# A change to a kernel

A Trainium2 kernel in raw Bass. Each change is traced through the code before it is run; then its result is given, and at the end why.

## The inputs

The reference program's inputs, by name, type and shape:

~~~text
x: float32 [4, 256, 256]
ctx_512: float32 [4, 256, 64]
L0_xattn_W0: float32 [8, 64, 32]
L0_xattn_a_self0: float32 [8, 32]
L0_xattn_a_neigh0: float32 [8, 32]
L0_xattn_b0: float32 [8, 32]
L0_xattn_W1: float32 [8, 256, 32]
L0_xattn_a_self1: float32 [8, 32]
L0_xattn_a_neigh1: float32 [8, 32]
L0_xattn_b1: float32 [8, 32]
L0_ffn_w_router: float32 [256, 8]
L0_ffn_w_gate: float32 [8, 256, 512]
L0_ffn_w_up: float32 [8, 256, 512]
L0_ffn_w_down: float32 [8, 512, 256]
L1_xattn_Wq: float32 [64, 64]
L1_xattn_Wk: float32 [64, 64]
L1_xattn_gamma_raw: float32 []
L1_ffn_ln1_w: float32 [256]
L1_ffn_ln2_w: float32 [256]
L1_ffn_Wq: float32 [256, 4096]
L1_ffn_Wk: float32 [256, 512]
L1_ffn_Wv: float32 [256, 512]
L1_ffn_Wo: float32 [4096, 256]
L1_ffn_Wr: float32 [256, 32]
L1_ffn_expert_bias: float32 [32]
L1_ffn_Wg: float32 [32, 256, 128]
L1_ffn_Wu: float32 [32, 256, 128]
L1_ffn_Wd: float32 [32, 128, 256]
L1_ffn_Wsg: float32 [256, 128]
L1_ffn_Wsu: float32 [256, 128]
L1_ffn_Wsd: float32 [128, 256]
~~~

## The kernel

This version passes the check below. Parts that the changes do not touch are left out, as marked.

~~~python
from contextlib import ExitStack
import numpy as np
import concourse.bass as bass
from concourse import mybir
P = 128
B, N, D = 4, 256, 256
T = B * N // P
NT = N // P
HC = D // P
FC = 64
GH, GO = 8, 32
E0, I0, K0 = 8, 512, 2
E1, I1, K1 = 32, 128, 8
TOPK = int(N * 0.3)
NH, KV, HD = 32, 4, 128
REP = NH // KV
# ... lines 17 to 47 left out
    def link(self, ins):
        self.n += 1
        ins.then_inc(self.sem, 1)
        self.eng.wait_ge(self.sem, self.n)
# ... lines 52 to 65 left out
def build(nc, x, ctxT, W0, W1, a_self0, a_neigh0, a_self1, a_neigh1, b01,
          w_router, w_gate, w_up, w_down, WqT, WkT, gamma, ln1, ln2, Wq, Wk, Wv, Wo, Wr, ebias,
          Wg, Wu, Wd, ident_in, ind_in, rope_q, rope_k, causal_in, before_in, out):
    with ExitStack() as ctx:
        def sb(name, shape, dt=F32):
            return ctx.enter_context(nc.sbuf_tensor(name, shape, dt))
        def sem(name):
            return ctx.enter_context(nc.semaphore(name))
        bank = [ctx.enter_context(nc.psum_tensor(f"bank{i}", [P, 512], F32)) for i in range(8)]
        xs = sb("xs", [P, T, D])
# ... lines 76 to 83 left out
        mv3 = sb("mv3", [P, T, 2])
        sd3 = sb("sd3", [P, 2, T])
        rstd3 = sb("rstd3", [P, 2, T])
        blend = sb("blend", [P, 2, T])
# ... lines 88 to 96 left out
        x3 = sim
# ... lines 98 to 124 left out
        def sb_early(name, shape, dt=F32):
            return early.enter_context(nc.sbuf_tensor(name, shape, dt))
# ... lines 127 to 159 left out
        def sb_sparse(name, shape, dt=F32):
            return sparse.enter_context(nc.sbuf_tensor(name, shape, dt))
# ... lines 162 to 167 left out
        before = sb_sparse("before", [P, P + TILES])
# ... lines 169 to 180 left out
        def sb_parts(name, shape, dt=F32R):
            return parts.enter_context(nc.sbuf_tensor(name, shape, dt))
# ... lines 183 to 196 left out
        gathered.enter_context(nc.sbuf_tensor("first_wo", [P, 2, REP, D], F32))
# ... lines 198 to 217 left out
        S = {n: sem(n) for n in (
            "x_in", "ident_in", "const_in", "gat_in", "gat1_in", "sim_in", "w_all_in", "before_in",
            "zero_out", "xg_in0", "xg_in1", "xg_in2", "y_out0", "y_out1", "y_out2",
            *(f"tok_in{t}" for t in range(T)),
            "att_in", "wqk_in", "wv_in", "wo_in", "moe_in0", "moe_in1",
            "dve_held", "pe_held", "pool_held", "sp_held",
# ... lines 224 to 254 left out
        def starts_in(k, lead):
            r, off = divmod(k + lead, UNITS)
            return r if off == 0 and 1 <= r < ROUNDS else None
        def quad_at(k, lag):
            j, off = divmod(k - lag - 9, QUAD)
            return j if off == 0 and 0 <= j < ALLQ else None
        def round_at(k, lag):
            r, off = divmod(k - lag, UNITS)
# ... lines 263 to 268 left out
        Q_BANK, S_BANK, PT_BANK, O_BANK, W_BANK = bank[0:2], bank[2:4], bank[4], bank[5], bank[6:8]
        BLOCKS = 2 * KV
        BU = 2 * REP
        AU = BLOCKS * BU
        JOBS = REP + 2
        JOB_AT = (-7, -6, -4, -3, -1, 1, 2, 4, 5, 7)
        FIRST, END = JOB_AT[0], AU + 7
        WQK_PARTS = [slice(0, HD)] + [slice(HD + 2 * HD * p, 3 * HD + 2 * HD * p) for p in range(REP // 2)]
        def placed(s, mod):
            if isinstance(s, int) and s < len(EARLY):
                e, half = EARLY[s]
                if e in (0, 3):
                    return half, (gate_0, up_0, down_0)
# ... lines 282 to 316 stand in the diff
            sp.dma_start(w0[:], W0).then_inc(S["gat_in"], 16)
            for j, a in enumerate((a_self0, a_neigh0)):
                sp.dma_start(avec[:, j, :], a.partition_broadcast(P)).then_inc(S["gat_in"], 16)
# ... lines 320 to 322 left out
            for j, a in enumerate((a_self1, a_neigh1)):
# ... lines 324 to 367 left out
            def load_queries(g):
                sp.dma_start(wq_g[:], Wq.rearrange("(c p) n -> p c n", p=P)[
                    :, :, g * REP * HD:(g + 1) * REP * HD]).then_inc(S["wqk_in"], 16)
# ... lines 371 to 389 left out
            sp.wait_ge(S["rows_out"], 16 * K0 * T)
            for j in range(3):
                load_rows(j)
            for j in range(TILES):
# ... lines 394 to 400 stand in the diff
                sp.dma_start(wo_g[:], Wo.rearrange("(g r p) n -> g p r n", g=KV, p=P)[g]).then_inc(S["wo_in"], 16)
            sp.wait_ge(S["tok_in3"], 16 * K0)
            load_output(0)
            for g in range(1, KV):
                if g >= 2:
                    sp.wait_ge(S["wqk_lo"], len(WQK_PARTS) * g)
                    load_queries(g)
                    sp.wait_ge(S["q_ready"], g * JOBS + 1)
                    load_values(g)
                sp.wait_ge(S["wo_lo"], REP // 2 * g)
                load_output(g)
            load_experts(1)
            for half in range(2):
                sp.wait_ge(mix[1]["acc"], 4 * E1 + 2 * half + 2)
                sp.dma_start(out.rearrange("b (u p) c -> p (b u) c", p=P)[:, 4 * half:4 * half + 4],
                             xs[:, 4 * half:4 * half + 4, :]).then_inc(S["out_done"], 16)
            sp.wait_ge(S["out_done"], 32)
        @block.tensor
        def _(pe):
            def similarity():
                pe.wait_ge(S["sim_in"], 48)
                for j in range(2):
                    for half in range(2):
                        pe.matmul(bank[4 + 2 * j + half][0:FC, :], wqk[:, j, :], ctx_all[:, 512 * half:512 * half + 512],
# ... lines 425 to 524 left out
            def turn_norm(which, w=None):
                for t in range(T + 2):
                    if t < T:
                        pe.wait_ge(S["norm_done"], which * T + t + 1)
                        if which * T + t >= 2:
                            pe.wait_ge(S["normT_copied"], which * T + t - 1)
                        for c in range(HC):
                            mm = pe.transpose(bank[t % 2][:, c * P:c * P + P], norm[:, t, c * P:c * P + P], ident[:])
                        mm.then_inc(S["normT_ready"], 1)
                    if w is not None and t >= 2:
                        E = w.shape[2]
                        pe.wait_ge(S["normT_copied"], which * T + t - 1)
                        for c in range(HC):
                            mm = pe.matmul(bank[2][:, (t - 2) * E:(t - 1) * E], actT[:, c, (t - 2) * P:(t - 1) * P],
                                           w[:, c, :], start=c == 0, stop=c == HC - 1)
                if w is not None:
                    mm.then_inc(S["logit_ready"], 1)
            GB, UB, DB = bank[0:2], bank[2:4], bank[4:8]
            def gate_up(s, mod):
# ... lines 544 to 551 stand in the diff
                        pe.wait_ge(S["actT_lo"], 4)
                        pe.wait_ge(S["rexp_done"], 2)
                    if s < 2:
                        pe.wait_ge(S["s_shift"], AU - 1 + s)
# ... lines 556 to 561 left out
                for dst, w in ((GB[mod % 2], gw), (UB[mod % 2], uw)):
                    for c in range(HC):
                        mm = split_product(pe, dst[:], [w[:, j, c, :] for j in range(2)],
# ... lines 565 to 567 left out
            def down(s, mod):
# ... lines 569 to 571 left out
                if isinstance(s, int) and s == 1:
                    pe.wait_ge(S["wo_added"], 2 * BLOCKS)
                if isinstance(s, int) and s == 3:
                    pe.wait_ge(S["rexp_done"], 3)
                if not isinstance(s, int) or s >= 2:
                    pe.wait_ge(m["acc"], s * 2 - 2)
                for j in range(4):
                    mm = split_product(
                        pe, DB[2 * (mod % 2) + j // 2][:, j % 2 * D:j % 2 * D + D],
                        [hidT[:, mod % 2, r, 0, j * P:j * P + P] for r in range(2)],
                        [dw[:, r, 0, :] for r in range(2)], True, True)
                    if j % 2 == 1:
                        mm.then_inc(m["down"], 1)
# ... lines 585 to 591 stand in the diff
                    mm = pe.transpose(turn2_bank(t)[:, c * P:c * P + P], norm2[:, t % 4, c * P:c * P + P], ident[:])
                mm.then_inc(S["norm2T_ready"], 1)
            def logits(half):
# ... lines 595 to 602 stand in the diff
                        mm = pe.matmul(logit_bank(half)[:, j, :], actT[:, c, t * P:t * P + P], wr1[:, c, :],
                                       start=c == 0, stop=c == HC - 1)
                mm.then_inc(S["logit_ready"], 1)
            def mixture():
# ... lines 607 to 613 left out
                for t in range(4, T):
                    turn2(t)
# ... lines 616 to 619 left out
            def rank_slots():
# ... lines 621 to 623 left out
                pe.matmul(bank[3][:, 0:T * E0], before[:, 0:P], marks, start=True, stop=False)
                for d in range(1, T):
                    pe.matmul(bank[3][:, d * E0:T * E0], ones[:], marks[:, 0:(T - d) * E0], start=False, stop=d == T - 1)
                for t in range(T):
                    mm = pe.matmul(bank[3][:, T * E0:(T + 1) * E0], ones[:], chosen[:, t, :], start=t == 0, stop=t == T - 1)
                mm.then_inc(S["count_ready"], 1)
            def sparse_mixture():
# ... lines 631 to 663 left out
                def down(j):
# ... lines 665 to 667 left out
                    for c in range(I0 // P):
                        mm = pe.matmul(YB[j % 2][:, 0:D], hgT[:, j % 2, c, :], flat_w[:, bass.ds(ats[j] + (2 * GU + c * D), D)],
# ... lines 670 to 686 left out
            def symmetric():
                pe.wait_ge(S["sig_kept"], T)
                for t in range(T):
                    b, nt = divmod(t, NT)
                    if t >= 2:
                        pe.wait_ge(S["aT_used"], t - 1)
                    for mt in range(NT):
                        mm = pe.transpose(bank[2 + t % 2][:, mt * P:mt * P + P],
                                          sig[:, b * NT + mt, nt * P:nt * P + P], ident[:])
                    mm.then_inc(S["aT_ready"], 1)
# ... lines 697 to 703 stand in the diff
            def attention():
                def project(n, blk, i):
                    g, half = ORDER[blk]
                    dst = Q_BANK[n % 2]
                    if n >= 2:
                        pe.wait_ge(S["q_taken"], n - 1)
# ... lines 710 to 720 stand in the diff
                            t = 4 * half + j
                            if n == 0 and j == 2:
                                turn_rows_norm(2)
                                turn_rows_norm(3)
                            pe.wait_ge(S["normT_copied"], T + t // 2 * 2 + 2)
                            for c in range(HC):
                                mm = pe.matmul(dst[:, j * HD:j * HD + HD], actT[:, c, t * P:t * P + P], wv_g[:, g % 2, c, :],
# ... lines 728 to 731 left out
                    pe.wait_ge(S["wqk_lo"], len(WQK_PARTS) * g + 1 + i // 2)
                    cols = slice((i - 1) * HD, i * HD)
                    for c in range(HC):
                        mm = split_product(
                            pe, dst[:], [wqk_r[:, g % 2, j, c, cols] for j in range(2)],
                            [actT_r[:, j, c, half * 512:half * 512 + 512] for j in range(2)], c == 0, c == HC - 1)
                    mm.then_inc(S["q_ready"], 1)
                def scores(u):
                    blk, g, half, r, b2 = unit_of(u)
                    b = blk % 2 * 2 + b2
                    if b2 == 0:
                        pe.wait_ge(S["q_rot"], turned(blk, 2 + r) + 1)
# ... lines 744 to 757 left out
                def weigh(u):
                    blk, g, half, r, b2 = unit_of(u)
                    t = NT * (blk % 2 * 2 + b2)
                    pe.wait_ge(S["pT_copied"], u + 1)
                    if u % BU == 0:
                        pe.wait_ge(S["q_taken"], blk * JOBS + 1)
# ... lines 764 to 768 left out
                def project_out(u):
                    blk, g, half, r, b2 = unit_of(u)
                    pe.wait_ge(S["o_copied"], u + 1)
                    if half == 0:
                        pe.wait_ge(S["wo_lo"], REP // 2 * g + 1 + r // 2)
                    if r == 0 and blk >= 1:
                        pe.wait_ge(S["wo_added"], 2 * (blk - 1) + b2 + 1)
                    if r == 0:
                        pe.wait_ge(S["nought_set"], 1)
                        pe.matmul(W_BANK[b2][:], nought[:, 0:P], nought[:], start=True, stop=False)
                    for nt in range(NT):
                        mm = split_product(
                            pe, W_BANK[b2][:, nt * D:nt * D + D],
                            [o_ring[:, u % O_RING, j, nt * P:nt * P + P] for j in range(2)],
                            [wo_r[:, g % 2, j, r, :] for j in range(2)], False, r == REP - 1 and nt == NT - 1)
                    mm.then_inc(S["o_used"], 1)
                for k in range(FIRST, END):
                    if 0 <= k - 2 < AU:
                        turn(k - 2)
                    if 0 <= k + 1 < AU:
# ... lines 789 to 799 stand in the diff
                        gate_up(s, s)
                    if 0 <= k - 3 < AU:
# ... lines 802 to 807 stand in the diff
            turn_norm(0, wr0)
            rank_slots()
            similarity()
            sparse_mixture()
            symmetric()
            for t in range(2):
                turn_rows_norm(t)
# ... lines 815 to 817 left out
        def _(act):
# ... lines 819 to 821 left out
            def graph_attention():
                FEAT, ZB, PTB = bank[0], bank[2:4], bank[4:6]
# ... lines 824 to 864 left out
            def high_parts(e, par):
                m = mix[1]
                act.wait_ge(expert_in[1][par], e * 24 + (48 - 24 * par))
                if isinstance(e, int) and e == 0:
                    act.wait_ge(S["q_ready"], BLOCKS * JOBS)
# ... lines 870 to 876 left out
            def gates(s, mod):
# ... lines 878 to 881 left out
                act.activation(silu[:, mod % 2, :], bank[mod % 2][:], ACT.Silu, scale=m["scale"]).then_inc(m["silu"], 1)
            def mixture():
                last = 2 * mix[1]["E"] - 2
                def body(s, mod):
                    gates(s, mod)
                    if isinstance(s, int) and s == AHEAD:
                        exps_of_logits(1)
                    if mod % 2 == 0 and (not isinstance(s, int) or s < last):
# ... lines 890 to 896 stand in the diff
                               ).then_inc(S["sq_done"], 1)
            def scaled_rows(t):
                act.wait_ge(S["rms_done"], t // 2 + 1)
                if t >= 4:
                    act.wait_ge(S["norm2T_ready"], t - 3)
                act.activation(norm2[:, t % 4, :], xs[:, t, :], ACT.Copy, scale=rms[:, t:t + 1]).then_inc(S["norm2_done"], 1)
            def copy_rows2(t):
# ... lines 904 to 907 left out
                ins.then_inc(S["normT_copied"], 1)
            def exps_of_logits(half):
                act.wait_ge(S["logit_ready"], 2 + half)
                act.activation(route[:, 0, 4 * half:4 * half + 4, :], logit_bank(half), ACT.Exp, scale=-1.0
                               ).then_inc(S["rexp_done"], 1)
            def sparse_mixture():
                GB, XB, HB, YB = bank[0:2], bank[4], bank[5], bank[6:8]
                def copy_rows(j):
# ... lines 916 to 918 left out
                    act.activation(xgT[:, j % 2].rearrange("p c n -> p (c n)"), XB[:, j % 2 * D:j % 2 * D + D], ACT.Copy
# ... lines 920 to 930 left out
                def copy_out(j):
# ... lines 932 to 934 left out
                    act.activation(yg[:, j % 3, :], YB[j % 2][:, 0:D], ACT.Copy).then_inc(S["y_copied"], 1)
# ... lines 936 to 945 left out
            def scaled_copy(which, t, src):
# ... lines 947 to 950 left out
                ins.then_inc(S["normT_copied"], 1)
# ... lines 952 to 961 left out
            def high_weights(g, p):
                if p == 0:
                    act.wait_ge(S["wqk_in"], 32 * g + 32)
                    if g >= 2:
                        act.wait_ge(S["q_ready"], JOBS * (g + 1))
                src = wk_g[:] if p == 0 else wq_g[:, :, 2 * HD * (p - 1):2 * HD * p]
                act.activation(wqk_r[:, g % 2, 0, :, WQK_PARTS[p]], src, ACT.Copy).then_inc(S["wqk_hi"], 1)
            def attention():
                act.wait_ge(S["att_in"], 48)
                def swap_halves(n, blk, i):
# ... lines 972 to 978 left out
                    act.activation(swap[64:P, m % 2, :], Q_BANK[n % 2][0:64, :], ACT.Copy).then_inc(S["q_swapped"], 1)
# ... lines 980 to 1005 left out
                for k in range(FIRST, END):
                    if 0 <= k - 4 < AU:
# ... lines 1008 to 1010 left out
                    if 0 <= k - 2 < AU:
                        copy_T(k - 2)
                    if 0 <= k < AU:
# ... lines 1014 to 1016 left out
                    if (part := wo_part_in(k)) is not None:
                        high_outputs(*part)
                    for t in ROWS_AT.get(k - 1, ()):
# ... lines 1020 to 1035 stand in the diff
                act.activation(gam[:, 1:2], gam[:, 0:1], ACT.Sigmoid).then_inc(S["gam_done"], 1)
                for j in range(2):
                    for half in range(2):
                        act.wait_ge(S["qk_ready"], 2 * j + half + 1)
                        act.activation(qkT[:, j, 512 * half:512 * half + 512], bank[4 + 2 * j + half][0:FC, :], ACT.Copy
                                       ).then_inc(S["qk_copied"], 1)
                for t in range(T):
                    act.wait_ge(S["sim_ready"], t + 1)
                    act.activation(sim[:, t, :], bank[4 + t % 4][:, 0:N], ACT.Copy).then_inc(S["sim_copied"], 1)
                    act.wait_ge(S["sim_copied"], t + 1)
                    act.activation(sig[:, t, :], sim[:, t, :], ACT.Sigmoid, scale=1.0 / 16).then_inc(S["sig_done"], 1)
            act.dma_start(xs[:], x.rearrange("b (u p) c -> p (b u) c", p=P)).then_inc(S["x_in"], 16)
# ... lines 1048 to 1055 left out
            act.activation(route[:, 0, :, 0:E0], route[:, 0, :, 0:E0], ACT.Exp).then_inc(S["rexp_done"], 1)
            for p in range(len(WQK_PARTS)):
# ... lines 1058 to 1060 left out
            for p in range(len(WQK_PARTS)):
# ... lines 1062 to 1073 left out
        def _(pool):
# ... lines 1075 to 1094 left out
            def low_parts(e, par=None):
# ... lines 1096 to 1098 left out
                for j, (w, r) in enumerate(((gate_w[:, par], gate_0[:] if first else gate_r[:, par]),
# ... lines 1100 to 1102 left out
                    pool.tensor_tensor(r[:, 1], w, r[:, 0].bitcast(F32), ALU.subtract).then_inc(m["wlo"], 1)
# ... lines 1104 to 1119 left out
            def low_weights(g, p):
                n = len(WQK_PARTS) * g + p + 1
                src = wk_g[:] if p == 0 else wq_g[:, :, 2 * HD * (p - 1):2 * HD * p]
                pool.wait_ge(S["wqk_hi"], n)
                pool.tensor_tensor(wqk_r[:, g % 2, 1, :, WQK_PARTS[p]], src,
                                   wqk_r[:, g % 2, 0, :, WQK_PARTS[p]].bitcast(F32), ALU.subtract).then_inc(S["wqk_lo"], 1)
            def inverse_rms(p):
                sl = slice(2 * p, 2 * p + 2)
                pool.wait_ge(S["sq_done"], 2 * p + 2)
                pool.tensor_scalar(ms[:, sl], ms[:, sl], EPS, None, ALU.add).then_inc(S["ms_done"], 1)
                pool.wait_ge(S["ms_done"], p + 1)
                pool.tensor_tensor(rms[:, sl], ms[:, sl], minus_half[:], ALU.pow).then_inc(S["rms_done"], 1)
            def low_outputs(g, p):
                pool.wait_ge(S["wo_hi"], REP // 2 * g + p + 1)
                pool.tensor_tensor(wo_r[:, g % 2, 1, 2 * p:2 * p + 2], wo_g[:, 2 * p:2 * p + 2],
                                   wo_r[:, g % 2, 0, 2 * p:2 * p + 2].bitcast(F32), ALU.subtract).then_inc(S["wo_lo"], 1)
# ... lines 1136 to 1152 left out
            def add_second(b, k):
                ts = (NT * b, NT * b + 1)
                done = 2 * NT * (b - 2) + NT * k
                for t in ts:
                    pool.wait_ge(S[f"tok_in{t}"], 16 * K0)
                    pool.tensor_scalar(ytok[:, k, t, :], ytok[:, k, t, :], w_tok[:, k, t:t + 1], None, ALU.mult
                                       ).then_inc(S["rest_scaled"], 1)
                for j, t in enumerate(ts):
                    pool.wait_ge(S["rest_scaled"], done + j + 1)
                    if k == 1:
                        pool.wait_ge(S["rest_added"], done - NT + j + 1)
                    pool.tensor_tensor(xs[:, t, :], xs[:, t, :], ytok[:, k, t, :], ALU.add).then_inc(S["rest_added"], 1)
            def inverse_root(dst, base, src, scale, eps_in, sem, n, m):
                pool.tensor_scalar(base, src, scale, eps_in, ALU.mult, ALU.add).then_inc(S["pow_base"], 1)
                pool.wait_ge(S["pow_base"], n)
                pool.tensor_tensor(dst, base, minus_half[:], ALU.pow).then_inc(sem, 1)
            def inverse_in(b):
# ... lines 1170 to 1172 left out
            def inverse_out(b):
                sl = slice(NT * b, NT * b + NT)
                pool.wait_ge(S["x3_var"], b + 1)
                inverse_root(rstd3[:, 1, sl], sd3[:, 1, sl], mv3[:, sl, 1], 1.0 + EPS, EPS * EPS, S["x3_rms"],
                             3 * (b - 2) + 2, b)
                inverse_root(rstd3[:, 0, sl], sd3[:, 0, sl], mv3[:, sl, 1], 1.0, EPS, S["x3_rms"], 3 * (b - 2) + 3, b)
            def mix_second(b):
                ts = (NT * b, NT * b + 1)
                pool.wait_ge(S["tok_lead"], b - 1)
                for t in ts:
                    pool.tensor_scalar(xs[:, t, :], xs[:, t, :], blend[:, 0, t:t + 1], None, ALU.mult
                                       ).then_inc(S["rest_blent"], 1)
                for j, t in enumerate(ts):
                    pool.wait_ge(S["rest_blent"], NT * (b - 2) + j + 1)
                    ins = pool.tensor_tensor(x3[:, t, :], x3[:, t, :], xs[:, t, :], ALU.add)
                ins.then_inc(S["x3_mixed"], 1)
            def normalise_second(b):
                pool.wait_ge(S["x3_rms"], 2 * (b - 2) + 2)
                for t in (NT * b, NT * b + 1):
                    pool.tensor_scalar(norm_rows(t), x3[:, t, :], mv3[:, t, 0:1], rstd3[:, 1, t:t + 1],
                                       ALU.subtract, ALU.mult).then_inc(S["norm_done"], 1)
            def residual(t):
# ... lines 1195 to 1201 stand in the diff
                pool.tensor_tensor(xs[:, t, :], xs[:, t, :], x3[:, t, :], ALU.add).then_inc(S["x3_added"], 1)
            for par in range(3):
                pool.wait_ge(S[f"y_out{par}"], 16 * len(range(par, TILES, 3)))
            for t in range(T):
                for k in range(K0):
                    pool.indirect_dma_start(
# ... lines 1208 to 1235 stand in the diff
                add_x3(t)
            later_low_parts()
        @block.vector
        def _(dve):
# ... lines 1240 to 1250 left out
            def layer_norm_tile(dst, t, src=xs):
                return dve.tensor_scalar(dst, src[:, t, :], mv[:, t, 0:1], rstd[:, t:t + 1], ALU.subtract, ALU.mult)
            heads = lambda ap: ap.rearrange("p (h o) -> p h o", h=GH)
            def prepare_vectors():
# ... lines 1255 to 1258 left out
                for j, at in enumerate((GH, 0)):
                    chain.link(dve.tensor_tensor(wa_tmp[0:FC, j, :], w0[:], avec[0:FC, j, :], ALU.mult))
                    chain.link(dve.tensor_reduce(wst0[:, at:at + GH], heads(wa_tmp[0:FC, j, :]), X, ALU.add))
# ... lines 1262 to 1271 left out
            def graph_attention():
# ... lines 1273 to 1280 left out
                def prep(r):
# ... lines 1282 to 1284 left out
                    dve.tensor_tensor(st_parts[ROW:, r % 2, :], MISC[ROW:TR, 0:N], st_parts[ROW:, r % 2, :].bitcast(F32),
                                      ALU.subtract).then_inc(S["st_copied"], 1)
# ... lines 1287 to 1317 left out
                def elu(j):
# ... lines 1319 to 1323 left out
                    dst = h1T[:, r, c, :] if r < B else x1T[:, r % 2, c, :]
# ... lines 1325 to 1353 left out
            def router0():
# ... lines 1355 to 1358 left out
                dve.tensor_tensor(R(0), logits, bcast(rcol[:, 0, :], 2, E0), ALU.subtract).then_inc(S["rmax_done"], 1)
                dve.wait_ge(S["rexp_done"], 1)
# ... lines 1361 to 1398 left out
            def router1(half, part):
                ts = slice(4 * half, 4 * half + 4)
                R = lambda j: route[:, j, ts, :]
                if part == 0:
                    dve.wait_ge(S["rexp_done"], 2 + half)
                    chain.link(dve.tensor_scalar(R(0), R(0), 1.0, None, ALU.add))
                    chain.link(dve.reciprocal(R(0), R(0)))
                    chain.link(dve.tensor_tensor(R(1), R(0), bcast(eb[:], 1, T // 2), ALU.add))
                    for t in range(4 * half, 4 * half + 4):
                        ins = dve.max(rtop[:, t, :], route[:, 1, t, :])
                    chain.link(ins)
                    return
                for t in range(4 * half, 4 * half + 4):
                    ins = dve.match_replace(route[:, 2, t, :], rtop[:, t, :], route[:, 1, t, :], -3.0e38)
                chain.link(ins)
                chain.link(dve.tensor_tensor(R(3), R(2), R(1), ALU.not_equal))
                chain.link(dve.tensor_tensor(R(4), R(3), R(0), ALU.mult))
                chain.link(dve.tensor_reduce(rcol[:, 0, ts], R(4), X, ALU.add))
                chain.link(dve.reciprocal(rcol[:, 1, ts], rcol[:, 0, ts]))
                dve.memset(wt1[:, E1, ts], 1.0)
                chain.link(dve.tensor_tensor(wt1[:, 0:E1, ts].rearrange("p e t -> p t e"), R(4),
                                             bcast(rcol[:, 1, ts], 2, E1), ALU.mult))
# ... lines 1421 to 1444 left out
            def split_activations(n, cols, count):
                dve.wait_ge(S["normT_copied"], n * T + cols.stop // P)
                dve.tensor_copy(actT_r[:, 0, :, cols], actT[:, :, cols]).then_inc(S["actT_hi"], 1)
                dve.wait_ge(S["actT_hi"], count)
                dve.tensor_tensor(actT_r[:, 1, :, cols], actT[:, :, cols], actT_r[:, 0, :, cols].bitcast(F32),
                                  ALU.subtract).then_inc(S["actT_lo"], 1)
            DB = bank[4:8]
            def multiply(s, mod):
# ... lines 1453 to 1457 left out
                dve.tensor_tensor(hidf[:, qp, :], silu[:, qp, :], bank[2 + qp][:], ALU.mult).then_inc(m["hidf"], 1)
# ... lines 1459 to 1482 left out
            def copy_rows2(t):
# ... lines 1484 to 1487 left out
                ins.then_inc(S["normT_copied"], 1)
# ... lines 1489 to 1522 left out
            def copy_norm(which, t):
                dve.wait_ge(S["normT_ready"], which * T + t + 1)
                dve.tensor_copy(actT[:, :, t * P:t * P + P], bank[t % 2][:, 0:D].rearrange("p (c n) -> p c n", c=HC)
                                ).then_inc(S["normT_copied"], 1)
            def learned():
                for t in range(T):
                    dve.wait_ge(S["aT_ready"], t + 1)
                    dve.tensor_tensor(x3[:, t, :], bank[2 + t % 2][:, 0:N], sig[:, t, :], ALU.add).then_inc(S["aT_used"], 1)
# ... lines 1531 to 1534 left out
            def gather(t):
                dve.wait_ge(S[f"tok_in{t}"], 16 * K0)
                for k in range(K0):
                    dve.scalar_tensor_tensor(xs[:, t, :], ytok[:, k, t, :], w_tok[:, k, t:t + 1], xs[:, t, :],
                                             ALU.mult, ALU.add).then_inc(S["tok_added"], 1)
                    dve.wait_ge(S["tok_added"], K0 * t + k + 1)
# ... lines 1541 to 1547 left out
            def measure(b):
                if b >= 2:
                    dve.wait_ge(S["rest_added"], 2 * NT * (b - 1))
                moments(mv, xs, tiles_of(b)[1]).then_inc(S["tok_var"], 1)
            def mix_learned(b):
                sl, ts = tiles_of(b)
# ... lines 1554 to 1558 left out
                dve.scalar_tensor_tensor(blend[:, 1, sl], mv[:, sl, 0], gam[:, 3:4], rstd[:, sl], ALU.mult, ALU.mult)
                lead = dve.tensor_scalar(blend[:, 0, sl], rstd[:, sl], gam[:, 3:4], 1.0, ALU.mult, ALU.add)
# ... lines 1561 to 1564 left out
                for t in ts:
                    ins = dve.scalar_tensor_tensor(x3[:, t, :], xs[:, t, :], blend[:, 0, t:t + 1], x3[:, t, :],
                                                   ALU.mult, ALU.add)
                chain.link(ins)
                moments(mv3, x3, ts).then_inc(S["x3_var"], 1)
            def measure_mixed(b):
                dve.wait_ge(S["x3_mixed"], b - 1)
                moments(mv3, x3, tiles_of(b)[1]).then_inc(S["x3_var"], 1)
            def normalise_rows(b):
                sl, ts = tiles_of(b)
                dve.wait_ge(S["x3_sd"], b + 1)
                chain.link(dve.reciprocal(rstd3[:, :, sl], sd3[:, :, sl]))
# ... lines 1577 to 1582 stand in the diff
                measure(0)
                gather(2)
                mix_learned(0)
                gather(3)
                measure(1)
                normalise_rows(0)
                mix_learned(1)
# ... lines 1590 to 1592 left out
            def attention():
                dve.wait_ge(S["att_in"], 48)
                def cosines(n, blk, i):
                    if i == 0:
                        half = blk % 2
                        dve.wait_ge(S["q_ready"], n + 1)
                        if blk >= 2:
                            dve.wait_ge(S["o_ready"], BU * (blk - 1))
                        dve.tensor_copy(vt[:, 4 * half:4 * half + 4, :], Q_BANK[n % 2].rearrange("p (t n) -> p t n", t=4)
                                        ).then_inc(S["q_taken"], 1)
                        return
                    m = turned(blk, i)
# ... lines 1605 to 1608 left out
                    dve.tensor_tensor(rot_c[:, m % 2].rearrange("p (b n) -> p b n", b=2),
                                      Q_BANK[n % 2].rearrange("p (b n) -> p b n", b=2),
                                      bcast(tab[:, 0, :], 1, 2), ALU.mult).then_inc(S["q_taken"], 1)
                def rotate(n, blk, i):
# ... lines 1613 to 1615 left out
                    dve.wait_ge(S["q_taken"], n + 1)
                    dve.wait_ge(S["q_sin"], m + 1)
                    if i == 1:
                        dst = kT[:, blk % 2 * 512:blk % 2 * 512 + 512]
                        if blk >= 2:
                            dve.wait_ge(S["s_ready"], BU * (blk - 1))
                    else:
                        head = blk * REP + i - 2
                        dst = qT[:, head % 4, :]
                        if head >= 4:
                            dve.wait_ge(S["s_ready"], 2 * (head - 4) + 2)
                    dve.tensor_tensor(dst, rot_c[:, m % 2], rot_s[:, m % 2], ALU.add).then_inc(S["q_rot"], 1)
# ... lines 1628 to 1647 left out
                def low_out(u):
                    dve.wait_ge(S["o_high"], u + 1)
                    dve.tensor_tensor(o_ring[:, u % O_RING, 1, :], O_BANK[:, 0:N],
                                      o_ring[:, u % O_RING, 0, :].bitcast(F32), ALU.subtract).then_inc(S["o_copied"], 1)
                def add_out(u):
                    blk, g, half, r, b2 = unit_of(u)
                    if r < REP - 1:
# ... lines 1655 to 1662 stand in the diff
                for k in range(FIRST, END):
                    if 0 <= k < AU:
                        shift(k)
                    if 0 <= k - 4 < AU:
                        low_out(k - 4)
                    if 0 <= k - 1 < AU:
                        normalise(k - 1)
                    if (q := job_in(k, 2)) is not None:
                        rotate(*q)
                    if (q := job_in(k, 1)) is not None:
# ... lines 1673 to 1687 stand in the diff
            dve.memset(eps[:, 0:1], EPS).then_inc(S["zero_done"], 1)
            prepare_vectors()
            dve.wait_ge(S["x_in"], 16)
            statistics(xs)
            inverses(0)
            graph_attention()
            statistics(xs)
# ... lines 1695 to 1707 left out
def kernel(**inputs):
    import concourse.bacc as bacc
    from concourse.bass_utils import run_bass_kernel_spmd
    a = {k: np.asarray(v) for k, v in inputs.items()}
# ... lines 1712 to 1721 left out
    before = np.zeros((P, P + TILES), np.float32)
# ... lines 1723 to 1754 left out
~~~

## The check

Each version is built for the chip and then run in the instruction-level simulator with its race detector on. The run must end, and the outputs must be finite and agree with the reference within bounds. A version can fail by a data race, a semaphore race, a deadlock, NaN or inf, wrong values, a read of memory that it has not written, or a refusal by the build. The simulator fills memory that was never written with NaN and refuses most reads of bytes that still belong to an earlier tile. The race detector takes semaphore waits and drains, with what follows from them, as order. Queue order serves between TensorE's matmuls and transposes, except in the row-tile case below; on another engine it does not order a compute instruction's write after an earlier compute instruction's read, whatever the distance. It also counts as data races, when nothing orders them, two engines on one PSUM bank and 32-partition quadrant, reads included; two matmuls from different row tiles of one tiling mode into one bank and quadrant; and two Pool instructions in which different Q7 cores both read or both write the same 16 partitions, the cores being counted from each operand's start partition. A wait on an engine's compute instruction covers its earlier compute instructions. Most reads of SBUF or PSUM bytes last written under another tensor's name are refused, padding included.

## Change 1, to the kernel above

~~~diff
--- before.py
+++ after.py
@@ -282,35 +282,32 @@
                 return half, tuple(w[:, e % 2] for w in (gate_r, up_r, down_r))
             return mod % 2, tuple(w[:, mod // 2] for w in (gate_r, up_r, down_r))
         def turn2_bank(t):
-            dst = Q_BANK[jobs_ahead(AU - 21 + 3 * (t // 2)) % 2] if t < 4 else (bank[1], bank[3])[t // 2 - 2]
-            return dst[:, t % 2 * D:t % 2 * D + D]
+            return (Q_BANK[0], Q_BANK[1], bank[1], bank[3])[t // 2][:, t % 2 * D:t % 2 * D + D]
         def logit_bank(half):
-            return (Q_BANK[jobs_ahead(LOGITS_AT) % 2] if half == 0 else bank[6])[:, 0:T // 2 * E1].rearrange("p (t e) -> p t e", t=T // 2)
-        ORDER = ((0, 0), (1, 0), (0, 1), (1, 1), (2, 0), (3, 0), (2, 1), (3, 1))
-        LAST_OF = (5, 7)
+            return (Q_BANK[0] if half == 0 else bank[6])[:, 0:T // 2 * E1].rearrange("p (t e) -> p t e", t=T // 2)
+        ORDER = ((0, 0), (1, 0), (0, 1), (1, 1), (2, 0), (2, 1), (3, 0), (3, 1))
         def unit_of(u):
             blk, rem = divmod(u, BU)
             return (blk, *ORDER[blk]) + divmod(rem, 2)
         def jobs_ahead(k):
             return sum(n // JOBS * BU + JOB_AT[n % JOBS] < k for n in range(BLOCKS * JOBS))
-        ROWS_AT = {3: (4, 5), 11: (6, 7)}
-        ROWS2_AT = {AU - 21: (0, 1), AU - 18: (2, 3)}
-        LOGITS_AT = AU - 16
+        ROWS_AT = {14: (4, 5), 19: (6, 7)}
         def job_in(k, lag=0):
             n = next((n for n in range(BLOCKS * JOBS) if n // JOBS * BU + JOB_AT[n % JOBS] == k - lag), None)
             return None if n is None else (n, *divmod(n, JOBS))
         def turn_bank(t):
-            return (W_BANK[t] if t < 2 else bank[2 + t]) if t < 4 else Q_BANK[jobs_ahead(3 + 8 * (t // 2 - 2)) % 2][:, t % 2 * D:t % 2 * D + D]
+            return (W_BANK[t] if t < 2 else bank[2 + t]) if t < 4 else Q_BANK[jobs_ahead(list(ROWS_AT)[t // 2 - 2]) % 2][:, t % 2 * D:t % 2 * D + D]
         def norm_rows(t):
             return norm[:, t, :] if t < 4 else norm2[:, t - 4, :]
         def turned(blk, i):
             return blk * (REP + 1) + i - 1
         def wqk_part_in(k):
-            g, p = next(((g, k - at) for g, at in ((2, 41), (3, 57)) if 0 <= k - at < 2 * len(WQK_PARTS)), (0, 1))
+            g, p = next(((g, k - at) for g, at in ((2, 41), (3, 59)) if 0 <= k - at < 2 * len(WQK_PARTS)), (0, 1))
             return (g, p // 2) if p % 2 == 0 else None
         def wo_part_in(k):
-            g, p = next(((g, k - at) for g, at in enumerate((-5, 13, 54, 70)) if 0 <= k - at < REP), (0, 1))
-            return (g, p // 2) if p % 2 == 0 else None
+            g, p = next(((g, k - at) for g, at in enumerate((-5, 18, 54, 70)) if 0 <= k - at < (2 * REP if g == 1 else REP)), (0, 1))
+            step = 4 if g == 1 else 2
+            return (g, p // step) if p % step == 0 else None
         block = ctx.enter_context(nc.Block())
         @block.sync
         def _(sp):
@@ -394,7 +391,7 @@
                 store_rows(j)
                 if j + 3 < TILES:
                     load_rows(j + 3)
-                if j == 2:
+                if j == 11:
                     sp.wait_ge(S["wqk_lo"], len(WQK_PARTS))
                     load_queries(1)
             def load_output(g):
@@ -544,8 +541,6 @@
                 m = mix[1]
                 half, (gw, uw, dw) = placed(s, mod)
                 if isinstance(s, int) and s < 6:
-                    if s < 2:
-                        pe.wait_ge(S["q_taken"], BLOCKS * JOBS - 1 + s)
                     if s < AHEAD:
                         pe.wait_ge(m["wlo"], 3 * s + 3)
                     if s == 0:
@@ -585,7 +580,7 @@
             def turn2(t):
                 pe.wait_ge(S["norm2_done"], t + 1)
                 if t < 4:
-                    pe.wait_ge(S["q_taken"], jobs_ahead(AU - 21 + 3 * (t // 2)) - 1)
+                    pe.wait_ge(S["q_taken"], BLOCKS * JOBS - 1 + t // 2)
                 else:
                     pe.wait_ge(mix[1]["hid"], 2)
                 for c in range(HC):
@@ -595,8 +590,6 @@
                 pe.wait_ge(S["normT_copied"], 2 * T + 4 * half + 4)
                 if half == 1:
                     pe.wait_ge(mix[1]["acc"], 4)
-                else:
-                    pe.wait_ge(S["q_taken"], jobs_ahead(LOGITS_AT) - 1)
                 for j in range(4):
                     t = 4 * half + j
                     for c in range(HC):
@@ -697,7 +690,7 @@
             def turn_rows_norm(t):
                 pe.wait_ge(S["norm_done"], T + t + 1)
                 if t >= 4:
-                    pe.wait_ge(S["q_taken"], jobs_ahead(3 + 8 * (t // 2 - 2)) - 1)
+                    pe.wait_ge(S["q_taken"], jobs_ahead(list(ROWS_AT)[t // 2 - 2]) - 1)
                 for c in range(HC):
                     mm = pe.transpose(turn_bank(t)[:, c * P:c * P + P], norm_rows(t)[:, c * P:c * P + P], ident[:])
                 mm.then_inc(S["normT_ready"], 1)
@@ -710,11 +703,6 @@
                     for at, ts in ROWS_AT.items():
                         if n == jobs_ahead(at):
                             pe.wait_ge(S["normT_copied"], T + ts[1] + 1)
-                    for at, ts in ROWS2_AT.items():
-                        if n == jobs_ahead(at):
-                            pe.wait_ge(S["normT_copied"], 2 * T + ts[1] + 1)
-                    if n == jobs_ahead(LOGITS_AT):
-                        pe.wait_ge(S["rexp_done"], 2)
                     if i == 0:
                         pe.wait_ge(S["wv_in"], 16 * max(g + 1, 2))
                         for j in range(4):
@@ -789,11 +777,10 @@
                         scores(k + 1)
                     if (q := job_in(k)) is not None:
                         project(*q)
-                    for t in ROWS_AT.get(k, ()):
-                        turn_rows_norm(t)
-                    for t in ROWS2_AT.get(k, ()):
-                        turn2(t)
-                    if k == LOGITS_AT:
+                    if k in (AU - 7, AU - 6):
+                        turn2(2 * (k - AU + 7))
+                        turn2(2 * (k - AU + 7) + 1)
+                    if k == AU - 4:
                         logits(0)
                     if k in (AU - 1, AU + 1, AU + 3):
                         s = (k - AU + 1) // 2
@@ -802,6 +789,8 @@
                         weigh(k - 3)
                     if 0 <= k - 5 < AU:
                         project_out(k - 5)
+                    for t in ROWS_AT.get(k, ()):
+                        turn_rows_norm(t)
             pe.wait_ge(S["ident_in"], 16)
             graph_attention()
             pe.wait_ge(S["const_in"], 16 * 5)
@@ -890,7 +879,7 @@
                         high_parts(s // 2 + 1, (mod // 2 + 1) % 2)
                 expert_steps(act, 2 * mix[1]["E"], body)
             def squares(t):
-                act.wait_ge(S["wo_added"], 2 * LAST_OF[t // 4] + t // 2 % 2 + 1)
+                act.wait_ge(S["wo_added"], 2 * (BLOCKS - 2) + t // 2 + 1)
                 if t >= 1:
                     act.wait_ge(S["sq_done"], t)
                 act.activation(sq[:], xs[:, t, :], ACT.Square, scale=1.0 / 16, accum_out=ms[:, t:t + 1]
@@ -1020,16 +1009,16 @@
                         scaled_copy(1, t, turn_bank(t))
                     if k in (AU, AU + 2, AU + 4):
                         gates((k - AU) // 2, (k - AU) // 2)
-                    for t in {AU - 27: (0, 1), AU - 26: (2, 3), AU + 4: (4, 5), AU + 5: (6, 7)}.get(k, ()):
+                    for t in {AU - 11: (0, 1), AU - 10: (2, 3), AU + 4: (4, 5), AU + 5: (6, 7)}.get(k, ()):
                         squares(t)
-                    for t in {AU - 25: (0, 1), AU - 24: (2, 3), AU + 5: (4, 5), AU + 6: (6, 7)}.get(k, ()):
+                    for t in {AU - 9: (0, 1), AU - 8: (2, 3), AU + 5: (4, 5), AU + 6: (6, 7)}.get(k, ()):
                         scaled_rows(t)
-                    for t in ROWS2_AT.get(k - 1, {AU + 6: (4, 5)}.get(k, ())):
+                    for t in {AU - 6: (0, 1), AU - 5: (2, 3), AU + 6: (4, 5)}.get(k, ()):
                         copy_rows2(t)
                     if k in (AU - 7, AU - 4, AU - 2):
                         e = (AU - 7, AU - 4, AU - 2).index(k)
                         high_parts(e, e % 2)
-                    if k == LOGITS_AT + 1:
+                    if k == AU - 3:
                         exps_of_logits(0)
             def similarity():
                 act.wait_ge(S["sim_in"], 48)
@@ -1195,7 +1184,7 @@
                 pool.wait_ge(S["norm_done"], T + t // 2 * 2 + 2)
                 pool.tensor_scalar(xs[:, t, :], x3[:, t, :], mv3[:, t, 0:1], rstd3[:, 0, t:t + 1],
                                    ALU.subtract, ALU.mult).then_inc(S["resid"], 1)
-                pool.wait_ge(S["resid"], 2 * t + 1)
+                pool.wait_ge(S["resid"], 2 * (t - 4) + 1)
                 pool.tensor_scalar(x3[:, t, :], x3[:, t, :], blend[:, 1, t:t + 1], None, ALU.subtract).then_inc(S["resid"], 1)
             def add_x3(t):
                 pool.wait_ge(S["norm2_done"], t + 1)
@@ -1208,28 +1197,26 @@
                         out=ytok[:, k, t, :], out_offset=None, in_=y_rows,
                         in_offset=bass.IndirectOffsetOnAxis(ap=slot[:, k, t:t + 1], axis=0)).then_inc(S[f"tok_in{t}"], 16)
             pool.wait_ge(S["att_in"], 48)
-            for k in range(K0):
-                add_second(2, k)
             for k in range(FIRST, END):
                 if (q := job_in(k, 1)) is not None:
                     sines(*q)
-                if k in (-4, -3):
-                    add_second(3, k + 4)
+                if k in (1, 4, 7, 9):
+                    add_second(*divmod((1, 4, 7, 9).index(k) + 4, 2))
                 if (part := wqk_part_in(k)) is not None:
                     low_weights(*part)
                 if (part := wo_part_in(k)) is not None:
                     low_outputs(*part)
-                if 2 <= k < 2 + len(WQK_PARTS):
-                    low_weights(1, k - 2)
-                for job, at in ((inverse_in, -4), (mix_second, -2), (inverse_out, 0), (normalise_second, 1)):
+                if k in (3, 5, 8, 11, 14):
+                    low_weights(1, (3, 5, 8, 11, 14).index(k))
+                for job, at in ((inverse_in, 7), (mix_second, 10), (inverse_out, 12), (normalise_second, 13)):
                     if k in (at, at + 5):
                         job(2 + (k - at) // 5)
-                if k in (9, 10, 11, 12, 26, 27, 28, 29):
-                    residual((9, 10, 11, 12, 26, 27, 28, 29).index(k))
-                if k in (AU - 26, AU - 25, AU + 5, AU + 6):
-                    inverse_rms((AU - 26, AU - 25, AU + 5, AU + 6).index(k))
-                if 0 <= k - (AU - 20) < 4:
-                    add_x3(k - (AU - 20))
+                if k in (28, 31, 34, 37):
+                    residual(4 + (k - 28) // 3)
+                if k in (AU - 10, AU - 9, AU + 5, AU + 6):
+                    inverse_rms((AU - 10, AU - 9, AU + 5, AU + 6).index(k))
+                if 0 <= k - (AU - 7) < 4:
+                    add_x3(k - (AU - 7))
                 if k in (AU - 7, AU - 4, AU - 2):
                     low_parts((AU - 7, AU - 4, AU - 2).index(k))
             for t in range(4, T):
@@ -1577,6 +1564,10 @@
                 for t in ts:
                     dve.tensor_scalar(norm_rows(t), x3[:, t, :], mv3[:, t, 0:1], rstd3[:, 1, t:t + 1],
                                       ALU.subtract, ALU.mult).then_inc(S["norm_done"], 1)
+            def residual(t):
+                chain.link(dve.tensor_scalar(xs[:, t, :], x3[:, t, :], mv3[:, t, 0:1], rstd3[:, 0, t:t + 1],
+                                             ALU.subtract, ALU.mult))
+                chain.link(dve.tensor_scalar(x3[:, t, :], x3[:, t, :], blend[:, 1, t:t + 1], None, ALU.subtract))
             def into_attention():
                 gather(0)
                 gather(1)
@@ -1655,8 +1646,8 @@
                         return
                     t = NT * (2 * half + b2)
                     rows = xs[:, t:t + NT, :]
-                    if blk in (0, 2):
-                        dve.wait_ge(S["resid"], 2 * (t + NT))
+                    if blk == 2:
+                        dve.wait_ge(S["resid"], 2 * (t - 4 + NT))
                     dve.wait_ge(S["o_used"], u + 1)
                     dve.tensor_tensor(rows, W_BANK[b2].rearrange("p (t c) -> p t c", t=NT), rows, ALU.add
                                       ).then_inc(S["wo_added"], 1)
@@ -1673,15 +1664,17 @@
                         cosines(*q)
                     if 0 <= k - 6 < AU:
                         add_out(k - 6)
-                    for job, at in ((measure, -5), (mix_learned, -3), (measure_mixed, -1)):
+                    for job, at in ((measure, 6), (mix_learned, 8), (measure_mixed, 11)):
                         if k in (at, at + 5):
                             job(2 + (k - at) // 5)
-                    if k == 15:
+                    if k == 22:
                         split_activations(1, slice(512, 1024), 3)
-                    if k == AU - 14:
+                    if k in (10, 12, 14, 16):
+                        residual((k - 10) // 2)
+                    if k == AU - 4:
                         split_activations(2, slice(0, 512), 4)
-                    if k in (AU - 12, AU - 10):
-                        router1(0, (k - (AU - 12)) // 2)
+                    if k in (AU - 2, AU - 1):
+                        router1(0, k - (AU - 2))
                     if k in (AU + 1, AU + 3):
                         multiply((k - AU - 1) // 2, (k - AU - 1) // 2)
             dve.memset(eps[:, 1:2], EPS * EPS)
~~~

### Trace

1. The hunks in order.
- Bank choice: `turn2_bank` and `logit_bank` use fixed Q_BANK slots.
- Order and schedule: `ORDER` is rearranged. `ROWS_AT` moves to 14 and 19. `wqk_part_in` moves its group-3 start to 59, and `wo_part_in` stretches group 1 from k=18.
- sync: `load_queries(1)` moves from tile 2 to tile 11.
- tensor: `gate_up` loses its `q_taken` wait. `turn2` and `logits(0)` move to the end, with new or removed waits. `project` loses two guards, and `turn_rows_norm` goes last in the trip.
- scalar: `squares`, `scaled_rows`, `copy_rows2` and `exps_of_logits` move.
- gpsimd: `residual` covers t=4..7 with rebased `resid` counts. `add_second`, `low_weights(1)`, `inverse_in`, `mix_second`, `inverse_out`, `normalise_second`, `inverse_rms` and `add_x3` move.
- vector: a new `residual` for t=0..3 uses the chain, the `resid` waits in `add_out` are rebased, and measures, splits and router move.

2. Constants: REP=8, JOBS=10, BLOCKS=8, BU=16, AU=128. Job n runs at 16*(n//10)+JOB_AT, so the last, n=79, is at 112+7=119.

3. Final banks. Does `turn2(0)` at k=121 write Q_BANK[0] before job 78 is drained? It waits `q_taken` >= 79+0, which covers job 78. t=2,3 wait for 80, which covers job 79 in Q_BANK[1]. `logits(0)` writes Q_BANK[0] after `normT_copied` >= 20, past the copies of t=0..3. `gate_up(0)` keeps `rexp_done` >= 2, after the logits were read. The removed `q_taken` waits are covered by those of `turn2`.

4. `ROWS_AT`. `jobs_ahead(14)` counts ten jobs of block 0 and those at 9, 10, 12, 13, giving 14 and Q_BANK[0], with wait `q_taken` >= 13, so job 12 is drained. Job 14 at k=15 waits `normT_copied` >= 14. `jobs_ahead(19)` is 17, giving Q_BANK[1] with wait 16, so job 15 is drained; job 17 at k=20 waits for 16 copies. No bank overlap.

5. Weight slots under the new `ORDER`. `high_weights(2,0)` at k=41 waits `q_ready` >= 30, the end of block 2, the last of group 0. Group 3 at k=59 waits 40, the end of block 3. `load_values(2)` waits for 21 and `load_values(3)` for 31, again the last readers. Group 1 parts: `project` at k=10 needs `wqk_lo` 6 (pool k=3), at 12 needs 7 (k=5), at 15 needs 8 (k=8), at 18 needs 9 (k=11), at 21 needs 10 (k=14). All are issued earlier.

6. Output weights: group 1 parts fall at 18, 22, 26, 30. `project_out(16)` at k=21 needs 5, unit 20 at k=25 needs 6, unit 24 at k=29 needs 7, unit 28 at k=33 needs 8. Satisfied. The default (0, 1) gives 1 % 2, so None.

7. Vector `residual` 0..3 at k=10, 12, 14, 16. Each of its two instructions is linked to the chain, and the earlier DVE reads of x3 in `normalise_rows` are covered by a wait on a later DVE instruction. `add_out` for block 0 comes at k=20 and 21, after them. The Trainium skill warns that DVE needs a semaphore for a same-engine read-after-write; the chain provides one.

8. Pool `residual` 4..7: counts run 1, 2 for t=4 and 3, 4 for t=5; the wait `2 * (t - 4) + 1` asks 1 and 3. `add_out` for block 2 has half=1, t=4 then 6, asking 4 and 8. These match.

9. `add_second`: the list divmods to (2,0), (2,1), (3,0), (3,1), with `done` 0, 2, 4, 6. `rest_scaled` and `rest_added` counts run in the same order. `measure(2)` at DVE k=6 needs `rest_added` 4, given by Pool k=4; `measure(3)` at k=11 needs 8, given at k=9. Closed.

10. The job loop on Pool now reads `((inverse_in, 7), (mix_second, 10), (inverse_out, 12), (normalise_second, 13))`, each run at `at` and `at + 5`. By hand:
- k=7: `inverse_in(2)`.
- k=10: `mix_second(2)`.
- k=12: `inverse_in(3)`, since 12 = 7+5 and it is first in the tuple, then `inverse_out(2)`.
- k=13: `normalise_second(2)`.
- k=15: `mix_second(3)`; k=17: `inverse_out(3)`; k=18: `normalise_second(3)`.

Before the change the starts were -4, -2, 0, 1: in(2) at -4, out(2) at 0, in(3) at 1, out(3) at 5.

11. Does anything depend on that sequence? `inverse_root` does `pool.tensor_scalar(base, ...).then_inc(S["pow_base"], 1)` and then `pool.wait_ge(S["pow_base"], n)`. `inverse_out` passes `3 * (b - 2) + 2` and `3 * (b - 2) + 3`: 2 and 3 for b=2, 5 and 6 for b=3. The call line of `inverse_in` is left out, but the gaps in that numbering are 1 and 4, so b=2 takes 1 and b=3 takes 4. In the old sequence in(2) made 1, out(2) made 2 and 3, in(3) made 4: exact. The diff changes neither these numbers nor `inverse_root`.

12. The new sequence: in(2) at k=7 raises `pow_base` to 1 and waits 1. At k=12 in(3) raises it to 2 and waits for 4. The increments to 3 and 4 are in `inverse_out(2)`, later on the same Pool queue. No other printed code increments `pow_base`. Pool therefore stops for ever at k=12.

13. Could the hidden argument be small enough to pass? A value of at most 2 would have let the old in(3) wait pass before its own base was written, leaving the following `pow` unordered with it. Even then `inverse_out(2)` would run its 3rd and 4th increments against waits for 2 and 3, each met before its own base lands. So that reading ends in a race rather than a pass.

14. What the stop drags along: `x3_rms` from `inverse_out(2)` never comes, so `norm_done` for t=4 stays unmet and `turn_rows_norm(4)` on the tensor engine at k=14 waits for ever. Job 14 and all later attention depend on it.

15. Ranking: the reversed `pow_base` numbering is met on every schedule, at Pool trip 12, before the late routing code. The other places traced close. The expected result is a wait that nothing can meet, a deadlock; a race through the unseen argument is the lesser possibility.

Verdict before the run: it deadlocks (chance of passing: 4 in 100).

### Result

The version deadlocked.

~~~text
DeadlockException: Deadlock detected!
simulate(): machine quiescent with 24 timeline(s) still parked — deadlock:
  core 0 I-10117: parked on SemWait { wait: SyncWait { sync_type: semaphore, id: 163, ant_name: Some("pow_base"), wait_mode: sem_ge_imm, wait_value: Some(4), wait_reg: None }, receive_overhead_ns: 35 }
  core 0 I-11971: parked on SemWait { wait: SyncWait { sync_type: semaphore, id: 160, ant_name: Some("tok_rms"), wait_mode: sem_ge_imm, wait_value: Some(2), wait_reg: None }, receive_overhead_ns: 7 }
  core 0 I-224: parked on SemWait { wait: SyncWait { sync_type: semaphore, id: 228, ant_name: Some("wqk_lo"), wait_mode: sem_ge_imm, wait_value: Some(10), wait_reg: None }, receive_overhead_ns: 0 }
  core 0 I-3651: parked on SemWait { wait: SyncWait { sync_type: semaphore, id: 245, ant_name: Some("o_copied"), wait_mode: sem_ge_imm, wait_value: Some(11), wait_reg: None }, receive_overhead_ns: 29 }
[cut]
~~~

## Trying a fix

Steps 10 to 12 found it. `I-10117` parks on `pow_base` at 4, the wait of `inverse_in(3)`; `tok_rms` at 2 and `wqk_lo` at 10 stay unmet behind it. The list is cut. Placing `inverse_out` before `inverse_in` restores in(2), out(2), in(3), out(3) for both users of trip 12, leaving all counts intact.

~~~diff
--- before.py
+++ after.py
@@ -1209,5 +1209,5 @@
                 if k in (3, 5, 8, 11, 14):
                     low_weights(1, (3, 5, 8, 11, 14).index(k))
-                for job, at in ((inverse_in, 7), (mix_second, 10), (inverse_out, 12), (normalise_second, 13)):
+                for job, at in ((inverse_out, 12), (inverse_in, 7), (mix_second, 10), (normalise_second, 13)):
                     if k in (at, at + 5):
                         job(2 + (k - at) // 5)
~~~

At trip 12 `inverse_out(2)` now raises `pow_base` to 2 and 3, then `inverse_in(3)` to 4. Its `x3_var` wait of 3 is met by `measure_mixed(2)` at vector trip 11, which needs only Pool trips up to 10, so no new cycle appears. The remaining risk is a hidden second fault, such as scratch in the left-out `moments` when `measure(3)` and `measure_mixed(2)` meet at trip 11, or in the moved late routing. A pass is more likely than not. Chance of passing: 70 in 100.

The patched version passed the check.

The run passes and confirms the new tuple order; a chip did not run it. The patch cures the fault with a real reordering, adding no wait and giving up no part of the change: at trip 12 only the order of the two Pool jobs moves. Tying the wait for 4 to `inverse_in(3)` rests on a left-out call line. The schedule hunks passed together, so none is proven alone.

## Why change 1 failed

The deciding rule comes from the code: a wait must not precede, on its own in-order queue, the only increments that could meet it. Before the change the starts -4 and 0 put `inverse_out(2)` at k=0 and `inverse_in(3)` at k=1, which protected the numbering whatever the tuple order. A chip would hang as well; the Trainium skill's hang page names unsatisfiable semaphore waits as a cause. Not run on a chip.

The trace in hindsight. The forecast of the trace was right, and for the real cause. Step 12 decided it, on the schedule of step 10 and the numbering of step 11. Step 11 inferred the argument of `inverse_in` from a gap, because its call line is left out; the message shows a wait for 4 on `pow_base`, which no printed call passes, and this bears the inference out against the doubt weighed in step 13.

Step 14 is likely false in "`turn_rows_norm(4)` on the tensor engine at k=14 waits for ever". The vector engine likely stops at k=13 on `tok_rms`, so `low_out(10)` at k=14 never raises `o_copied` to 11. The message shows a wait for 11, whereas the printed `project_out(10)` comes only at k=15; the tensor engine was therefore likely parked in `weigh(11)`, in left-out lines, ahead of `turn_rows_norm(4)`. The patched version passed, so no second fault stood behind this one.

To carry over. When jobs on one in-order queue share a semaphore and wait for counts fixed in advance, list the calls in issue order after their start trips move, including the tuple order where two fall on one trip, and compare that with the count each call waits for.
